# AdaLN-modulated transformer block with linear attention and lookup-table feed-forward weights

A Trainium2 kernel in raw Bass, and a series of changes to it. Each change is traced through the code, then its result is given.

The kernel handles eight groups of 512 rows (two batches of 2048), with one instruction queue per engine and explicit semaphores between the queues. Phase A (`stage_a`) has twelve slots per group. It projects keys, values and queries, forms positive features, and sums the key-value products per batch while the next group is normalised, transposed and modulated. In the same slots the vector engine turns feed-forward indices in `w_ffn` into table values, counted by `look`. Phase B (`stage_b`) applies attention, the gates and the feed-forward network. Side work such as modulation columns and attention matrices hangs in dictionaries keyed by slot, which `run(extra, o)` executes.

## The inputs

The reference program's inputs, by name, type and shape:

~~~text
L0_attn_hidden_states: float32 [2, 2048, 512]
L0_attn_q_w: float32 [512, 512]
L0_attn_q_b: float32 [512]
L0_attn_k_w: float32 [512, 512]
L0_attn_k_b: float32 [512]
L0_attn_v_w: float32 [512, 512]
L0_attn_v_b: float32 [512]
L0_attn_o_w: float32 [512, 512]
L0_attn_o_b: float32 [512]
L0_ffn_lut: float32 [16]
L0_ffn_gate_idx: int32 [1376, 512]
L0_ffn_up_idx: int32 [1376, 512]
L0_ffn_down_idx: int32 [512, 1376]
L0_c: float32 [2, 512]
L0_wmod: float32 [512, 3072]
~~~

## The kernel

This version passes the check below. Parts that the changes do not touch are left out, as marked.

~~~python
from contextlib import ExitStack
import concourse.bass as bass
from concourse import mybir
ALU = mybir.AluOpType
ACT = mybir.ActivationFunctionType
AX = mybir.AxisListType
F32 = mybir.dt.float32
F16 = mybir.dt.float16
U32 = mybir.dt.uint32
I32 = mybir.dt.int32
RMAX = bass.bass_isa.ReduceOp.max
P = 128
BATCHES, SEQ, HID = 2, 2048, 512
HEADS = 16
HEAD = HID // HEADS
INTER = 1376
TABLE = 16
KC = HID // P
GROUP = 512
TILES = GROUP // P
GROUPS = BATCHES * SEQ // GROUP
PER_BATCH = SEQ // GROUP
FC = -(-INTER // P)
TAIL = INTER - (FC - 1) * P
OUTS = 2 * TILES + KC
LN_EPS = 1e-5
ATTN_EPS = 1e-6
EXPONENT, MAGNITUDE = 0x7F800000, 0x7FFFFFFF
PARTS = 3
PIECES = FC * PARTS
LOOK_0, LOOK_PAIR, LOOK_5, LOOK_6, LOOK_7 = 5, 7, 4, 3, 3
LOOK_A = LOOK_0 + 2 * LOOK_PAIR + LOOK_5 + LOOK_6 + LOOK_7
LOOK_B0 = PIECES - LOOK_A
LOOK_STEPS = [
    ("bit", "m1", 2, None, 0), ("bit", "m2", 4, None, 0), ("ones", "m0", None, None, 0),
    ("leaf", "b", 1, None, 3), ("leaf", "r", 0, None, 3), ("leaf", "c", 2, None, 3), ("leaf", "d", 3, None, 3),
    ("pick", "r", "m1", "b", 5), ("pick", "c", "m1", "d", 7), ("leaf", "b", 4, None, 8), ("leaf", "d", 5, None, 9),
    ("pick", "r", "m2", "c", 9), ("pick", "b", "m1", "d", 11), ("leaf", "c", 6, None, 12), ("leaf", "d", 7, None, 13),
    ("bit", "m0", 8, None, 15), ("pick", "c", "m1", "d", 15), ("pick", "b", "m2", "c", 17),
    ("pick", "r", "m0", "b", 18), ("store", None, "r", None, 19),
]
LOOK_BUFS = ("r", "b", "c", "d", "m0", "m1", "m2")
STEPS = len(LOOK_STEPS)
C_MAX, C_AMAX, C_POW, C_INV = 0, 8, 16, 24
S_K, S_V, S_Q, S_H1, S_H2, S_LUT, S_M0, S_M1 = range(8)
C_SPLIT, C_INV_K, C_INV_V, C_INV_Q, C_NEG_Q, C_INV_G, C_HID, C_INV_D, C_INV_O, C_TMP = 32, 33, 34, 35, 36, 37, 38, 39, 40, 42
def adaln_kernel(nc, x, qwT, qb, kwT, kb, vwT, vb, owT, ob, lut, gateT, upT, downT, cT, wmod, out):
    with ExitStack() as ctx:
        def sb(name, shape, dt):
            return ctx.enter_context(nc.sbuf_tensor(name, shape, dt))
        def sem(name):
            return ctx.enter_context(nc.semaphore(name))
        def part(arena, start, dt, *dims):
            n = 1
            for d in dims:
                n *= d
            words = n * (2 if dt == F16 else 4) // 4
            v = arena[:, start:start + words]
            if dt != U32:
                v = v.bitcast(dt)
            if len(dims) == 2:
                v = v.rearrange("p (a b) -> p a b", a=dims[0])
            elif len(dims) == 3:
                v = v.rearrange("p (a b c) -> p a b c", a=dims[0], b=dims[1])
            elif len(dims) == 4:
                v = v.rearrange("p (a b c d) -> p a b c d", a=dims[0], b=dims[1], c=dims[2])
            return v
        tile_w = KC * GROUP
        arena = sb("arena", [P, 4 * tile_w], U32)
# ... lines 70 to 76 left out
        ffn_idx = w_ffn[:, :].bitcast(I32).rearrange("p (j w k n) -> p j w k n", j=FC, w=PARTS, k=KC)
        look_buf = sb("look_buf", [P, len(LOOK_BUFS), GROUP], U32)
        look_flat = look_buf[:, :, :].rearrange("p a b -> p (a b)")
        raw = [part(w_ffn, i * tile_w, F32, KC, HID) for i in range(3)]
# ... lines 81 to 99 left out
        kp = part(shared, 2 * v_w, F32, 2, HID)
        k_t = part(shared, 2 * v_w + 2 * HID, F32, 1, HID)[:, 0]
        k_e = part(shared, 2 * v_w + 3 * HID, F32, 1, HID)[:, 0]
        q_e = part(shared, 2 * v_w + 4 * HID, F32, 1, HID)[:, 0]
# ... lines 104 to 136 left out
        bank = [ctx.enter_context(nc.psum_tensor(f"bank{i}", [P, HID], F32)) for i in range(8)]
        kv_bank = [bank[6 + i][:, 0:2 * (P + 1)].rearrange("p (k n) -> p k n", k=2) for i in range(2)]
        qp_dram = nc.dram_tensor("qp_dram", (GROUPS, P, KC * GROUP), F32, kind="Internal").ap()
        def sems(names):
            return (sem(n) for n in names.split())
# ... lines 142 to 174 left out
        def chunked(w, k=KC):
            return w.rearrange("(k p) n -> p k n", k=k)
        def flat(v):
            return v.rearrange("p k n -> p (k n)")
        def c1(i):
            return sc[:, bass.ds(i, 1)]
        def rows_of(j):
            return P if j < FC - 1 else TAIL
        def last_use(j):
            return j - 1 if j >= 2 else -j
        def wait_apart(eng, s, n):
            eng.wait_ge(s, n)
            eng.sem_inc(waited, 1)
        def run(extra, at):
            for piece in extra.get(at, ()):
                piece()
        XN_SLOT, XT_SLOT, M_LATE = 3, 5, 1
        ROW_BANK, COL_BANK = (4, 5, 0, 1), (7, 0)
        def primed(eng, pairs):
            for s, n in pairs:
                eng.sem_inc(s, n)
        @block.sync
        def _(sp):
# ... lines 198 to 200 left out
            def load_mod(m):
                sp.dma_start(mod_raw[m], chunked(wmod[:, m * HID:(m + 1) * HID])).then_inc(mod_in[m], 16)
# ... lines 203 to 216 left out
            def load_indices(j, s):
                m = rows_of(j)
                for w, src in ((0, gateT), (1, upT)):
                    sp.dma_start(ffn_idx[:, j, w, :, 0:m], chunked(src[:, j * P:j * P + m])).then_inc(s, 16)
                sp.dma_start(ffn_idx[0:m, j, 2].rearrange("p k n -> p (k n)"), downT[j * P:j * P + m, :]).then_inc(s, 16)
# ... lines 222 to 233 left out
            def stage_a(g, par, load):
                if load:
                    sp.wait_ge(xT_done, 4 * g + 4)
                    sp.dma_start(xg[:, par], xv[g + 2]).then_inc(x_in[par], 16)
                sp.wait_ge(qp_done, 4 * g + 8)
                sp.dma_start(qp_dram[g], flat(qp[:])).then_inc(qp_out, 16)
# ... lines 240 to 248 left out
            stage_a(6, 0, False)
            sp.wait_ge(proj_done, OUTS * 7 + 2 * OUTS)
            sp.wait_ge(qp_out, 16 + 16)
            sp.dma_start(flat(q0), qp_dram[0]).then_inc(q0_in, 16)
# ... lines 253 to 284 left out
        def _(pool):
            primed(pool, ((h_done, 4), (kp_done, 4), (qp_done, 4), (nmr_done, 2), (qn_done, 4), (h2_done, 4),
                          (nmr2_done, 2), (hid_done, FC), (y_done, 4)))
            step = [0]
            def link(ins):
                step[0] += 1
                ins.then_inc(pool_step, 1)
                pool.wait_ge(pool_step, step[0])
            link(pool.memset(ident[:], 0.0))
# ... lines 294 to 301 left out
            def all_max(n, count):
                pool.wait_ge(maxed, count)
                pool.partition_all_reduce(c1(C_AMAX + n), c1(C_MAX + n), P, RMAX).then_inc(reduced, 1)
                pool.wait_ge(reduced, count)
# ... lines 306 to 315 left out
            def norm_a(n):
                wait_apart(pool, xn_done, 4 * n)
                norm(n, stats_done, ve_done, rstd_done, nmr_done)
            def h_lo_a(n, par, c):
                pool.wait_ge(h_f_done, 4 * n + c + 5)
                pool.tensor_tensor(h[:, par, 1, c], h_f[:, c % 2], h[:, par, 0, c], ALU.subtract).then_inc(h_done, 1)
            def stage_a(g, par, more, extra={}, late=0):
                for o in range(OUTS):
                    if more and o == XN_SLOT:
                        norm_a(g + 1)
                    run(extra, o)
            def qn_lo(n, c):
                k = 4 * n + c + 1
                pool.wait_ge(qn_hi_done, k)
                pool.tensor_tensor(qn[:, 1, c], qn_f[:, c % 2], qn[:, 0, c], ALU.subtract).then_inc(qn_done, 1)
            def xob(n, par):
                wait_apart(pool, x_in[par], 64 + 16 * (n // 2 + 1))
                wait_apart(pool, obga_ready, n // PER_BATCH + 1)
                for t in range(TILES):
                    pool.tensor_tensor(xg[:, par, t], xg[:, par, t], obga[:, n // PER_BATCH], ALU.add).then_inc(xob_done, 1)
            def xn_b(n, par, rows):
                wait_apart(pool, xn_done, 4 * GROUPS)
                norm(n, stats2_done, ve2_done, rstd2_done, nmr2_done)
                wait_apart(pool, x2T_done, 4 * n + 4)
                for t in range(TILES):
                    pool.tensor_scalar(rows[:, t], xg[:, par, t], rstd[:, t:t + 1], nmr[:, t:t + 1],
                                       ALU.mult, ALU.add).then_inc(xn2_done, 1)
            def h_lo_b(n, par, c):
                pool.wait_ge(h2_f_done, 4 * n + c + 5)
                pool.tensor_tensor(h[:, par, 1, c], h_f[:, c % 2], h[:, par, 0, c], ALU.subtract).then_inc(h2_done, 1)
# ... lines 346 to 354 left out
            def h2_max():
                pool.wait_ge(xn_done, 4 * 1 + 4)
                all_max(S_H2, 6)
            def clear_tail():
                pool.wait_ge(cols_done, 2)
                pool.memset(w_ffn[:, (FC - 1) * PARTS * GROUP:PIECES * GROUP], 0).then_inc(consts, 1)
            pool.wait_ge(rows_in, 5 * 16)
            stage_a(0, 0, True, {4: [h2_max, clear_tail]})
            with pool.Fori(0, 2) as pair:
                for par in (1, 0):
                    stage_a(2 * pair + (2 - par), par, True)
            stage_a(5, 1, True)
            def m0_max():
                pool.wait_ge(xn_done, 4 * 7 + 4)
                pool.wait_ge(kp_done, 4 * 6 + 3 + 4)
                pool.wait_ge(k_read, 4 * 6 + 4)
                all_max(S_M0, 7)
            stage_a(6, 0, True, {6: [m0_max]}, M_LATE)
            stage_a(7, 1, False, {2: [lambda: xob(0, 0)], 5: [lambda: qn_lo(0, 0)], 6: [lambda: qn_lo(0, 1)],
                                  8: [lambda: qn_lo(0, 2)], 9: [lambda: qn_lo(0, 3), lambda: xn_b(0, 0, xg[:, 1])]})
            for c in range(KC):
                h_lo_b(0, 0, c)
            def hid_lo(g, j):
                m, i = rows_of(j), j % 2
                pool.wait_ge(hid_hi_done, FC * g + j + 1)
                pool.tensor_tensor(hid[0:m, i, 1], hid_f[0:m, i], hid[0:m, i, 0], ALU.subtract).then_inc(hid_done, 1)
            def stage_b(g, par, more, load, extra={}):
                n, np = g + 1, 1 - par
                before = {1: [lambda: qn_lo(n, 0)], 2: [lambda: qn_lo(n, 1)], 3: [lambda: qn_lo(n, 2), lambda: xob(n, np)],
                          4: [lambda: qn_lo(n, 3)], 9: [lambda: h_lo_b(n, np, 1)], 10: [lambda: h_lo_b(n, np, 3)]}
                after = {6: [lambda: xn_b(n, np, xn2)], 8: [lambda: h_lo_b(n, np, 0)], 9: [lambda: h_lo_b(n, np, 2)]}
                for j in range(FC):
                    if more:
                        run(before, j)
                    hid_lo(g, j)
                    if more:
                        run(after, j)
                    run(extra, j)
                for t in range(TILES):
                    pool.wait_ge(y_read, 4 * g + t + 5)
                    pool.tensor_tensor(xg[:, par, t], xg[:, par, t], y_t[:, t % 2], ALU.add).then_inc(y_done, 1)
            def m1_max():
                pool.wait_ge(h2_done, 4 * 2 + 4 + 1)
                all_max(S_M1, 8)
            stage_b(0, 0, True, True)
            stage_b(1, 1, True, True, {8: [m1_max]})
            with pool.Fori(0, 2) as pair:
                for par in range(2):
                    stage_b(2 * pair + (2 + par), par, True, True)
            stage_b(6, 0, True, False)
            stage_b(7, 1, False, False)
        @block.scalar
        def _(act):
            primed(act, ((h_f_done, 4), (k_pos, 4), (q_read, 4), (z_read, 4), (h2_f_done, 4),
                         (silu_g_done, 1)))
            act.wait_ge(c_in, 16)
            act.activation(silu_c, ct, ACT.Silu).then_inc(silu_done, 1)
            def h_chunk(par, c, h_f_sem, scale, bias):
                act.activation(h[:, par, 0, c], bank[c % 2][:], ACT.Identity, bias=bias, scale=scale)
                act.activation(h_f[:, c % 2], bank[c % 2][:], ACT.Identity, bias=bias, scale=scale).then_inc(h_f_sem, 1)
            def h_a(n, par, c):
                b = n // PER_BATCH
                act.wait_ge(xT_done, 4 * n + c + 1)
                act.wait_ge(h_done, 4 * n + c + 3)
                if c == 0:
                    act.wait_ge(proj_done, OUTS * n + OUTS)
                h_chunk(par, c, h_f_done, modm[:, 0, c, bass.ds(b, 1)], modm[:, 1, c, bass.ds(b, 1)])
            def v_out(g, t):
                act.wait_ge(proj_done, OUTS * g + 2 * t + 2 + 2 * OUTS)
                act.wait_ge(kv_done, 4 * g + t + 3)
                act.activation(v_one[:, t % 2, :, 0:P],
                               bank[2 + (2 * t + 1) % 4][:].rearrange("p (k n) -> p k n", k=KC),
                               ACT.Copy, scale=c1(C_INV_V)).then_inc(v_read, 1)
            def k_acts(g, t):
                act.wait_ge(k_read, 4 * g + t + 1)
                act.wait_ge(kp_done, 4 * g + t + 4)
                act.wait_ge(kv_done, 4 * g + t + 3)
                act.activation(k_e, k_t, ACT.Relu, scale=-1.0).then_inc(k_neg, 1)
                act.activation(kp[:, t % 2], k_t, ACT.Relu).then_inc(k_pos, 1)
                act.wait_ge(k_neg, 4 * g + t + 1)
                act.activation(k_e, k_e, ACT.Exp, scale=-1.0).then_inc(k_act, 1)
            def q_acts(g, c):
                act.wait_ge(proj_done, OUTS * g + 2 * TILES + c + 1 + 2 * OUTS)
                act.wait_ge(qp_done, 4 * g + c + 4)
                if c == 0:
                    act.wait_ge(qp_out, 16 * g + 16)
                src = bank[2 + c]
                act.activation(q_e, src[:], ACT.Relu, bias=qb_neg[:, c:c + 1], scale=c1(C_NEG_Q)).then_inc(q_neg, 1)
                act.activation(qp[:, c], src[:], ACT.Relu, bias=qb_col[:, c:c + 1], scale=c1(C_INV_Q)).then_inc(q_read, 1)
                act.wait_ge(q_neg, 4 * g + c + 1)
                act.activation(q_e, q_e, ACT.Exp, scale=-1.0).then_inc(q_act, 1)
            def xn_a(n, par, t):
                if t == 0:
                    act.wait_ge(nmr_done, 2 * n + 4)
                act.activation(xg[:, par, t], xg[:, par, t], ACT.Identity, bias=nmr[:, t:t + 1],
                               scale=rstd[:, t:t + 1]).then_inc(xn_done, 1)
            def stage_a(g, par, more, extra={}, late=0):
                for o in range(OUTS):
                    if o < 2 * TILES and o % 2 == 1:
                        v_out(g, o // 2)
                        k_acts(g, o // 2)
                    if more and o == XN_SLOT:
                        for t in range(TILES):
                            xn_a(g + 1, 1 - par, t)
                    if o >= 2 * TILES:
                        q_acts(g, o - 2 * TILES)
                    if more and 0 <= o - late - XT_SLOT < KC:
                        h_a(g + 1, 1 - par, o - late - XT_SLOT)
                    run(extra, o)
            def qs_all(n, q, s, count):
                act.wait_ge(s, count)
                for c in range(KC):
                    act.activation(q[:, c], q[:, c], ACT.Copy,
                                   scale=ksq[:, bass.ds(n // PER_BATCH, 1), c]).then_inc(qs_done, 1)
            def den(n, c):
                k = 4 * n + c + 1
                act.wait_ge(z_done, k)
                act.wait_ge(qn_done, k + 2)
                act.activation(qn_f[:, c % 2], bank[c % 2][:], ACT.Copy, bias=ATTN_EPS / SEQ).then_inc(z_read, 1)
            def qn_hi(n, c):
                act.wait_ge(qn_f_done, 4 * n + c + 1)
                if c == 0:
                    act.wait_ge(o_done, 4 * n + 4)
                act.activation(qn[:, 0, c], qn_f[:, c % 2], ACT.Copy).then_inc(qn_hi_done, 1)
            def h_b(n, par, c):
                b = n // PER_BATCH
                act.wait_ge(x2T_done, 4 * n + c + 5)
                act.wait_ge(h2_done, 4 * n + c + 3)
                if c == 0:
                    act.wait_ge(up_done, FC * n + FC)
                h_chunk(par, c, h2_f_done, modm[:, 2, c, bass.ds(b, 1)], modm[:, 3, c, bass.ds(b, 1)])
            def row_out(i):
                act.wait_ge(rows_done, i + 1)
                act.activation((ga_row, gb_row)[i // 2][:, i % 2], bank[ROW_BANK[i]][:], ACT.Copy).then_inc(rows_read, 1)
            act.wait_ge(nmr_done, 4)
            for t in range(TILES):
                act.activation(xg[:, 0, t], xg[:, 0, t], ACT.Identity, bias=nmr[:, t:t + 1],
                               scale=rstd[:, t:t + 1]).then_inc(xn_done, 1)
            act.wait_ge(h1_ready, 1)
            for c in range(KC):
# ... lines 495 to 510 left out
            def silu_gate(g, j):
                m = rows_of(j)
                act.wait_ge(gate_done, FC * g + j + 1)
                act.wait_ge(hid_f_done, FC * g + FC + last_use(j))
                act.activation(silu_g[0:m, j % 2], bank[6][0:m], ACT.Silu, scale=c1(C_INV_G)[0:m]).then_inc(silu_g_done, 1)
            def hid_hi(g, j):
                m, i = rows_of(j), j % 2
                act.wait_ge(hid_f_done, FC * g + j + 1 + FC)
                act.wait_ge(down_done, FC * g + FC + last_use(j))
                act.activation(hid[0:m, i, 0], hid_f[0:m, i], ACT.Copy).then_inc(hid_hi_done, 1)
            def stage_b(g, par, more, load):
                n, np = g + 1, 1 - par
# ... lines 523 to 544 left out
        def _(dve):
            primed(dve, ((kv_read, 2), (look, STEPS), (hid_f_done, FC), (y_read, 4)))
            step = [0]
            def link(ins):
                step[0] += 1
                ins.then_inc(dve_step, 1)
                dve.wait_ge(dve_step, step[0])
            def pow2(n):
                link(dve.tensor_scalar(c1(C_TMP), c1(C_AMAX + n), 1e-30, None, ALU.max))
                bits = c1(C_TMP).bitcast(U32)
                link(dve.tensor_scalar(c1(C_POW + n).bitcast(U32), bits, EXPONENT, None, ALU.bitwise_and))
                link(dve.tensor_scalar(c1(C_INV + n).bitcast(U32), bits, EXPONENT, EXPONENT,
                                       ALU.bitwise_and, ALU.bitwise_xor))
            def absmax(src, n):
                axis = {1: AX.X, 2: AX.XY, 3: AX.XYZ}[len(src.shape) - 1]
                dve.tensor_reduce(c1(C_MAX + n), src, axis, ALU.max, apply_absolute_value=True).then_inc(maxed, 1)
# ... lines 561 to 569 left out
            def inverse(col, n):
                link(dve.scalar_tensor_tensor(c1(col), c1(C_POW + S_H1), 2.0 ** -23, c1(C_POW + n), ALU.mult, ALU.mult))
            def mod_columns(s, n):
                src = bank[COL_BANK[s // 2]][:, 0:2 * KC * BATCHES].rearrange("p (s k b) -> p s k b", s=2, k=KC)
                dve.tensor_scalar(mods[:, s], src[:, 0], 1.0, None, ALU.add)
                link(dve.tensor_scalar(mods[:, s + 1], src[:, 1], 1.0, 0.0, ALU.mult, ALU.add))
                absmax(mods[:, s:s + 2], n)
            def mod_scale(s, n):
                pow2(n)
                link(dve.tensor_scalar(c1(C_SPLIT), c1(C_INV + n), 2.0 ** 8, None, ALU.mult))
                link(dve.tensor_scalar(modm[:, s:s + 2].rearrange("p a b c -> p (a b c)"),
                                       mods[:, s:s + 2].rearrange("p a b c -> p (a b c)"), c1(C_SPLIT), None, ALU.mult))
            def stats_a(n, par):
                dve.wait_ge(x_in[par], 16 * (n // 2 + 1))
                dve.wait_ge(nmr_done, 2 * n + 2)
                for t in range(TILES):
                    dve.bn_stats(stats[:, t], xg[:, par, t]).then_inc(stats_raw, 1)
                for t in range(TILES):
                    wait_apart(dve, stats_raw, 4 * n + t + 1)
                    dve.bn_aggr(mv[:, t], stats[:, t]).then_inc(stats_done, 1)
# ... lines 590 to 599 left out
            pow2(S_LUT)
            link(dve.tensor_scalar(c1(C_SPLIT), c1(C_INV + S_LUT), 2.0 ** 13, None, ALU.mult))
            link(dve.tensor_scalar(lut_s, lut_f, c1(C_SPLIT), None, ALU.mult))
            link(dve.tensor_copy(tab_h[:, :, 0], lut_s))
            link(dve.tensor_tensor(tab_h[:, :, 1], lut_s, tab_h[:, :, 0], ALU.subtract))
# ... lines 605 to 608 left out
            absmax(raw[0], S_K)
            weight(0, S_K, 2, C_INV_K)
            dve.wait_ge(cols_done, 1)
            mod_columns(0, S_H1)
            dve.wait_ge(reduced, 3)
            mod_scale(0, S_H1)
            inverse(C_INV_K, S_K)
            dve.sem_inc(h1_ready, 1)
            dve.wait_ge(raw_in[1], 16)
# ... lines 618 to 622 left out
            weight(2, S_Q, 5, C_INV_Q)
            link(dve.tensor_scalar(c1(C_NEG_Q), c1(C_INV_Q), -1.0, None, ALU.mult))
            dve.wait_ge(rows_in, 5 * 16)
            link(dve.tensor_scalar(qb_neg[:], qb_col[:], -1.0, None, ALU.mult))
            dve.sem_inc(q_ready, 1)
            def h2_columns():
                dve.wait_ge(cols_done, 2)
                mod_columns(2, S_H2)
            def h2_scales():
                dve.wait_ge(reduced, 6)
                mod_scale(2, S_H2)
                e_l, e_h, r_l, r_h = c1(C_POW + S_LUT), c1(C_POW + S_H2), c1(C_INV + S_LUT), c1(C_INV + S_H2)
                link(dve.scalar_tensor_tensor(c1(C_INV_G), e_l, 2.0 ** -23, e_h, ALU.mult, ALU.mult))
                link(dve.scalar_tensor_tensor(c1(C_HID), r_l, 2.0 ** -34, r_h, ALU.mult, ALU.mult))
                link(dve.tensor_tensor(c1(C_TMP), e_l, e_h, ALU.mult))
                link(dve.tensor_tensor(c1(C_TMP + 1), c1(C_TMP), c1(C_TMP), ALU.mult))
                link(dve.scalar_tensor_tensor(c1(C_INV_D), c1(C_TMP + 1), 2.0 ** -5, e_l, ALU.mult, ALU.mult))
            def clamp(row, temps):
                sign, size = (temps[:, i].bitcast(U32) for i in range(2))
                link(dve.tensor_scalar(sign.bitcast(F32), row, 0.0, None, ALU.is_ge))
                link(dve.tensor_scalar(size, row.bitcast(U32), MAGNITUDE, None, ALU.bitwise_and))
                link(dve.tensor_scalar(sign.bitcast(F32), sign.bitcast(F32), 2.0, -1.0, ALU.mult, ALU.add))
                link(dve.scalar_tensor_tensor(row, size.bitcast(F32), 0.25, sign.bitcast(F32), ALU.max, ALU.mult))
            def look_step(p, wide, i, done):
                kind, dst, a, b, need = LOOK_STEPS[i]
                words = w_ffn[:, bass.ds(p * GROUP, GROUP * (2 if wide else 1))]
                def buf(k):
                    k = LOOK_BUFS.index(k)
                    return look_wide[k] if wide else look_buf[:, k]
                if done + need:
                    dve.wait_ge(look, done + need)
                if kind == "bit":
                    ins = dve.tensor_scalar(buf(dst), words, a, None, ALU.bitwise_and)
                elif kind == "ones":
                    ins = dve.tensor_scalar(buf(dst).bitcast(I32), words.bitcast(I32), 31, 31,
                                            ALU.logical_shift_left, ALU.arith_shift_right)
                elif kind == "leaf":
                    ins = dve.tensor_scalar(buf(dst), buf("m0"), tab_x[:, a:a + 1], tab[:, 2 * a:2 * a + 1],
                                            ALU.bitwise_and, ALU.bitwise_xor)
                elif kind == "store":
                    ins = dve.tensor_copy(words, buf(a))
                else:
                    ins = dve.copy_predicated(buf(dst), buf(a), buf(b))
                ins.then_inc(look, 1)
            def in_twos(first, pieces):
                return [(first + p, p + 1 < pieces) for p in range(0, pieces, 2)]
            def lookup(units, before, share, shares):
                total = len(units) * STEPS
                if share == 0:
                    dve.wait_ge(look, before)
                    dve.sem_clear(look)
                for i in range(total * share // shares, total * (share + 1) // shares):
                    p, wide = units[i // STEPS]
                    look_step(p, wide, i % STEPS, i // STEPS * STEPS)
            def k_bias(g, t):
                dve.wait_ge(proj_done, OUTS * g + 2 * t + 1 + 2 * OUTS)
                dve.wait_ge(k_pos, 4 * g + t + 4)
                dve.scalar_tensor_tensor(k_t, bank[2 + 2 * t % 4][:], c1(C_INV_K), kb_row[:], ALU.mult, ALU.add).then_inc(k_read, 1)
            def kp_out(g, t):
                dve.wait_ge(k_act, 4 * g + t + 1)
                dve.tensor_tensor(kp[:, t % 2], k_e, kp[:, t % 2], ALU.add).then_inc(kp_done, 1)
            def qp_sum(g, c):
                dve.wait_ge(q_act, 4 * g + c + 1)
                dve.tensor_tensor(qp[:, c], q_e, qp[:, c], ALU.add).then_inc(qp_done, 1)
            def h_lo_a(n, par, c):
                dve.wait_ge(h_f_done, 4 * n + c + 5)
                dve.tensor_tensor(h[:, par, 1, c], h_f[:, c % 2], h[:, par, 0, c], ALU.subtract).then_inc(h_done, 1)
            def kv_sum(g):
                dve.wait_ge(kv_done, 4 * g + 8)
                for i in range(2):
                    acc = kv[:, g // PER_BATCH, 2 * i:2 * i + 2]
                    dve.wait_ge(kv_read, 2 * g + i + 1)
                    dve.tensor_tensor(acc, acc, kv_bank[i], ALU.add).then_inc(kv_read, 1)
            def stage_a(g, par, more, look=None, extra={}, late=0):
                if more:
                    stats_a(g + 1, 1 - par)
                for o in range(OUTS):
                    if o < 2 * TILES and o % 2 == 1:
                        k_bias(g, o // 2)
                    if o in (2, 4, 6, 8):
                        kp_out(g, o // 2 - 1)
                    if o > 2 * TILES:
                        qp_sum(g, o - 2 * TILES - 1)
                    if more and 0 <= o - late - XT_SLOT - 1 < KC:
                        h_lo_a(g + 1, 1 - par, o - late - XT_SLOT - 1)
                    run(extra, o)
                    if o == OUTS - 2:
                        kv_sum(g)
                    if look:
                        units, before, share, shares = look
                        lookup(units, before, share + o, shares)
                qp_sum(g, KC - 1)
            def m_att(b):
                link(dve.tensor_scalar(ksq[:, b], kv[:, b, :, P], 1.0 / SEQ, None, ALU.mult))
                link(dve.tensor_scalar(krec[:], kv[:, b, :, P], 1e-30, None, ALU.max))
                link(dve.reciprocal(krec[:], krec[:]))
                for c in range(KC):
                    a = kv[:, b, c, 0:P]
                    link(dve.scalar_tensor_tensor(a, a, krec[:, c:c + 1], vb_row[:, c * P:(c + 1) * P], ALU.mult, ALU.add))
                    link(dve.tensor_tensor(a, a, same_head[:], ALU.mult))
                dve.sem_inc(att_done, 1)
            def m_attT(b):
                dve.wait_ge(attT_done, b + 1)
                dve.tensor_copy(att_T[b], bank[0][:].rearrange("p (k n) -> p k n", k=KC)).then_inc(attT_read, 1)
            def m_out(b, c):
                dve.wait_ge(m_done, b * KC + c + 1)
                dve.tensor_tensor(m_full[:, b * KC + c], bank[(c + 1) % 2][:], ga_row[:, b], ALU.mult).then_inc(m_read, 1)
            def m_max(b):
                dve.wait_ge(m_read, b * KC + KC)
                absmax(m_full[:, b * KC:b * KC + KC], S_M0 + b)
            def m_scale(b):
                dve.wait_ge(reduced, 7 + b)
                pow2(S_M0 + b)
                link(dve.tensor_scalar(c1(C_SPLIT), c1(C_INV + S_M0 + b), 2.0 ** 13, None, ALU.mult))
                link(dve.tensor_scalar(c1(C_INV_O + b), c1(C_POW + S_M0 + b), 2.0 ** -29, None, ALU.mult))
            def m_cut(b, c):
                c = b * KC + c
                link(dve.tensor_scalar(m_tmp[b], m_full[:, c], c1(C_SPLIT), None, ALU.mult))
                link(dve.tensor_copy(m_split[:, c, 0], m_tmp[b]))
                link(dve.tensor_tensor(m_split[:, c, 1], m_tmp[b], m_split[:, c, 0], ALU.subtract))
            def o_bias(b):
                link(dve.tensor_tensor(obga[:, b], obga[:, b], ga_row[:, b], ALU.mult))
                dve.sem_inc(obga_ready, 1)
            def qn_full(n, q, c):
                k = 4 * n + c + 1
                dve.wait_ge(z_read, k + 4)
                dve.reciprocal(qn_f[:, c % 2], qn_f[:, c % 2]).then_inc(rec_done, 1)
                dve.wait_ge(rec_done, k)
                dve.scalar_tensor_tensor(qn_f[:, c % 2], q[:, c], 2.0 ** 15, qn_f[:, c % 2],
                                         ALU.mult, ALU.mult).then_inc(qn_f_done, 1)
            def x1_tile(n, par, t):
                k = 4 * n + t + 1
                dve.wait_ge(o_done, k + 4)
                dve.wait_ge(xob_done, k)
                dve.scalar_tensor_tensor(xg[:, par, t], bank[t % 2][:], c1(C_INV_O + n // PER_BATCH), xg[:, par, t],
                                         ALU.mult, ALU.add).then_inc(x1_done, 1)
                dve.wait_ge(x1_done, k)
                if t == 0:
                    dve.wait_ge(nmr2_done, 2 * n + 2)
                dve.bn_stats(stats[:, t], xg[:, par, t]).then_inc(stats2_raw, 1)
                wait_apart(dve, stats2_raw, k)
                dve.bn_aggr(mv[:, t], stats[:, t]).then_inc(stats2_done, 1)
            dve.wait_ge(idx_first, 6 * 16)
            pair_steps = -(-LOOK_PAIR // 2) * STEPS
            stage_a(0, 0, True, (in_twos(0, LOOK_0), STEPS, 0, OUTS), {3: [h2_columns], 5: [h2_scales]})
            steps_0 = -(-LOOK_0 // 2) * STEPS
            dve.wait_ge(look, steps_0)
            dve.sem_inc(look, pair_steps - steps_0)
            dve.wait_ge(idx_rest, (FC - 2) * 3 * 16)
            with dve.Fori(0, 2) as pair:
                units = in_twos(LOOK_PAIR * pair + LOOK_0, LOOK_PAIR)
                for par in (1, 0):
                    stage_a(2 * pair + (2 - par), par, True, (units, pair_steps, (1 - par) * OUTS, 2 * OUTS))
            dve.wait_ge(rows_read, 4)
            stage_a(5, 1, True, (in_twos(LOOK_0 + 2 * LOOK_PAIR, LOOK_5), pair_steps, 0, OUTS),
                    {0: [lambda: clamp(ga_row[:, 0], hid_f)], 6: [lambda: m_att(0)], 11: [lambda: m_attT(0)]})
            dve.wait_ge(look, LOOK_5 // 2 * STEPS)
            dve.sem_inc(looked, 1)
            first_6 = LOOK_A - LOOK_7 - LOOK_6
            stage_a(6, 0, True, ([(first_6 + p, False) for p in range(LOOK_6)], LOOK_5 // 2 * STEPS, 0, OUTS),
                    {3: [lambda: m_out(0, 0), lambda: m_out(0, 1)],
                     4: [lambda: m_out(0, 2), lambda: m_out(0, 3)], 5: [lambda: m_max(0)], 6: [lambda: o_bias(0)],
                     8: [lambda: m_scale(0)], 9: [lambda: m_cut(0, 0)], 10: [lambda: m_cut(0, 1)], 11: [lambda: m_cut(0, 2)]}, M_LATE)
            def look_7(*shares):
                for share in shares:
                    lookup([(first_6 + LOOK_6 + p, False) for p in range(LOOK_7)], LOOK_6 * STEPS, share, OUTS)
            stage_a(7, 1, False, extra={
                0: [lambda: m_cut(0, 3), lambda: look_7(0, 1), lambda: dve.sem_inc(m_ready, 1)], 1: [lambda: look_7(2, 3)],
                2: [lambda: qn_full(0, q0, 0)], 4: [lambda: qn_full(0, q0, 1)], 6: [lambda: qn_full(0, q0, 2)],
                8: [lambda: qn_full(0, q0, 3), lambda: look_7(4, 5)],
                9: [lambda: x1_tile(0, 0, 0), lambda: look_7(6), lambda: x1_tile(0, 0, 1), lambda: look_7(7),
                    lambda: x1_tile(0, 0, 2), lambda: x1_tile(0, 0, 3)]})
            look_7(8, 9, 10)
            def hid_full(g, j):
                m, i = rows_of(j), j % 2
                k = FC * g + j + 1
                dve.wait_ge(silu_g_done, k + 1)
                dve.wait_ge(up_done, k + 2 * FC)
                dve.wait_ge(hid_done, FC * g + FC + last_use(j))
                dve.scalar_tensor_tensor(hid_f[0:m, i], bank[7][0:m], c1(C_HID)[0:m], silu_g[0:m, i],
                                         ALU.mult, ALU.mult).then_inc(hid_f_done, 1)
            def y_tile(g, t):
                k = 4 * g + t + 1
                dve.wait_ge(y_done, k + 2)
                dve.scalar_tensor_tensor(y_t[:, t % 2], bank[2 + t][:], c1(C_INV_D), gb_row[:, g // PER_BATCH],
                                         ALU.mult, ALU.mult).then_inc(y_read, 1)
            def look_b(share):
                lookup([(PIECES - LOOK_B0 + p, False) for p in range(LOOK_B0)], LOOK_7 * STEPS, share, FC - 3)
            def stage_b(g, par, more, load, looks=False, extra={}, early={}):
                n, np = g + 1, 1 - par
                before = {5: [lambda: x1_tile(n, np, 1)], 6: [lambda: x1_tile(n, np, 3)]}
                after = {0: [lambda: qn_full(n, qp, 0)], 1: [lambda: qn_full(n, qp, 1)], 2: [lambda: qn_full(n, qp, 2)],
                         3: [lambda: qn_full(n, qp, 3)], 4: [lambda: x1_tile(n, np, 0)], 5: [lambda: x1_tile(n, np, 2)]}
                for j in range(FC):
                    if more:
                        run(before, j)
                    run(early, j)
                    hid_full(g, j)
                    if more:
                        run(after, j)
                    run(extra, j)
                    if looks and j < FC - 2:
                        if j:
# ... lines 826 to 842 left out
            stage_b(0, 0, True, True, True, {
                6: [lambda: clamp(ga_row[:, 1], y_t), lambda: o_bias(1)], 7: [lambda: clamp(gb_row[:, 0], y_t)],
                8: [lambda: clamp(gb_row[:, 1], y_t)]})
            stage_b(1, 1, True, True, extra={
                2: [lambda: m_att(1)], 6: [lambda: m_attT(1)], 7: [lambda: m_out(1, 2), lambda: m_out(1, 3), lambda: m_max(1)],
                8: [lambda: m_scale(1)], 9: [lambda: m_cut(1, 0), lambda: m_cut(1, 1)],
# ... lines 849 to 856 left out
        def _(pe):
# ... lines 858 to 866 left out
            def turn(src, c, done):
                for t in range(TILES):
                    last = pe.transpose(bank[c % 2][:, t * P:(t + 1) * P], src[:, t, c * P:(c + 1) * P], ident[:])
                last.then_inc(done, 1)
            def xT_a(n, par, c):
                if c == 0:
                    pe.wait_ge(xn_done, 4 * n + 4)
                pe.wait_ge(h_f_done, 4 * n + c + 3)
                turn(xg[:, par], c, xT_done)
            def out_a(g, par, o):
# ... lines 877 to 880 left out
                elif o % 2 == 0:
                    pe.wait_ge(k_read, 4 * g + (o - 4) // 2 + 1)
                else:
                    pe.wait_ge(v_read, 4 * g + (o - 5) // 2 + 1)
# ... lines 885 to 889 left out
                else:
                    c = o - 2 * TILES
                    pairs = [((whi[:, 2, k, c * P:(c + 1) * P], wlo[:, 2, k, c * P:(c + 1) * P]), (hi, lo))
                             for k, (hi, lo) in enumerate(h_chunks)]
                three(bank[2 + o % 4][:], pairs).then_inc(proj_done, 1)
            def kv_a(g, t):
                pe.wait_ge(kp_done, 4 * g + t + 5)
# ... lines 897 to 904 left out
                last.then_inc(kv_done, 1)
            def stage_a(g, par, more, extra={}, late=0, first=False):
                for o in range(OUTS):
                    if first and o in (0, 1, 2 * TILES):
                        pe.wait_ge(w_split, min(o + 1, 3))
                    out_a(g, par, o)
                    if first and o == 3:
                        pe.wait_ge(maxed, 3)
                    if o in (3, 5, 7, 9):
                        kv_a(g, (o - 3) // 2)
                    if more and 0 <= o - late - XT_SLOT < KC:
                        xT_a(g + 1, 1 - par, o - late - XT_SLOT)
                    run(extra, o)
# ... lines 918 to 926 left out
            def m_prod(b, c):
# ... lines 928 to 934 left out
                elif c > 1:
                    pe.wait_ge(m_read, b * KC + c - 1)
                pe.matmul(bank[(c + 1) % 2][:], att_T[b][:, c], owt[b][:, c], start=True, stop=True).then_inc(m_done, 1)
            def z_piece(n, q, c):
                pe.wait_ge(qs_done, 4 * n + c + 1)
                if c < 2:
                    pe.wait_ge(h2_f_done, 4 * n + c + 3)
                else:
                    pe.wait_ge(z_read, 4 * n + c + 3)
                pe.matmul(bank[c % 2][:], same_head[:], q[:, c], start=True, stop=True).then_inc(z_done, 1)
            def o_piece(n, t):
                b = n // PER_BATCH
# ... lines 947 to 953 left out
                pairs = [((qn[:, 0, c, t * P:(t + 1) * P], qn[:, 1, c, t * P:(t + 1) * P]),
                          (m_split[:, b * KC + c, 0], m_split[:, b * KC + c, 1])) for c in range(KC)]
                three(bank[t % 2][:], pairs).then_inc(o_done, 1)
            def t_piece(n, rows, c):
                if c == 0:
# ... lines 959 to 973 left out
            def row(i, s):
                pe.wait_ge(mod_in[s], 16)
                for k in range(KC):
                    last = pe.matmul(bank[ROW_BANK[i]][:], silu_cr[:, k, i % 2], mod_raw[s][:, k],
                                     start=(k == 0), stop=(k == KC - 1))
                last.then_inc(rows_done, 1)
# ... lines 980 to 990 left out
            def row_b(b):
                pe.wait_ge(h_f_done, 4 + 3 + b)
                row(2 + b, 5)
            def columns_b():
                pe.wait_ge(rows_read, 3)
                columns(2, 4)
# ... lines 997 to 1002 left out
            stage_a(6, 0, True, {3: [lambda: m_prod(0, 0), lambda: m_prod(0, 1)],
                                 4: [lambda: m_prod(0, 2), lambda: m_prod(0, 3)], 5: [lambda: pe.wait_ge(m_read, KC)]}, M_LATE)
            stage_a(7, 1, False, {0: [lambda: pe.wait_ge(h_f_done, 4 * 8 + 4)],
                                  2: [lambda: z_piece(0, q0, 0), lambda: z_piece(0, q0, 1)],
# ... lines 1007 to 1010 left out
            def gate_up(g, par, j, w, dst):
                m = rows_of(j)
                pairs = [((ffn[:, j, w, k, 0:m, 0], ffn[:, j, w, k, 0:m, 1]), (h[:, par, 0, k], h[:, par, 1, k]))
                         for k in range(KC)]
                return three(dst[0:m], pairs)
            def gate(g, par, j):
                if j == 0:
                    pe.wait_ge(h2_done, 4 * g + 8)
                pe.wait_ge(silu_g_done, FC * g + j + 1)
                gate_up(g, par, j, 0, bank[6]).then_inc(gate_done, 1)
            def up(g, par, j):
                pe.wait_ge(hid_f_done, FC * g + FC + j)
                gate_up(g, par, j, 1, bank[7]).then_inc(up_done, 1)
            def down(g, j, tilewise=False):
                m, i = rows_of(j), j % 2
# ... lines 1026 to 1074 left out
_INS = ["x", "qwT", "qb", "kwT", "kb", "vwT", "vb", "owT", "ob", "lut", "gateT", "upT", "downT", "cT", "wmod"]
def kernel(**inputs):
# ... lines 1077 to 1080 left out
    def t(name):
        return np.ascontiguousarray(np.asarray(inputs[name]).T)
    def a(name):
        return np.ascontiguousarray(np.asarray(inputs[name]))
# ... lines 1085 to 1093 left out
    for name in _INS:
        arrays[f"in_{name}"] = laid[name]
        args.append(nc.dram_tensor(f"in_{name}", laid[name].shape, _mybir.dt.from_np(laid[name].dtype),
                                   kind="ExternalInput").ap())
    args.append(nc.dram_tensor("out_0", laid["x"].shape, _mybir.dt.float32, kind="ExternalOutput").ap())
# ... lines 1099 to 1102 left out
~~~

## The check

Each version is built for the chip and then run in the instruction-level simulator with its race detector on. The run must end, and the outputs must be finite and agree with the reference within bounds. A version can fail by a data race (a PSUM bank conflict among them), a semaphore race, a deadlock, NaN or inf, wrong values, a read of memory that it has not written, or a refusal by the build. The simulator fills memory that was never written with NaN and refuses most reads of bytes that still belong to an earlier tile.

## Change 1, to the kernel above

~~~diff
--- before.py
+++ after.py
@@ -697,6 +697,7 @@
                 if more:
                     stats_a(g + 1, 1 - par)
                 for o in range(OUTS):
+                    run(extra, o)
                     if o < 2 * TILES and o % 2 == 1:
                         k_bias(g, o // 2)
                     if o in (2, 4, 6, 8):
~~~

This adds a call of `run(extra, o)` at the top of each `o` iteration in the vector engine's `stage_a`, ahead of `k_bias`, and keeps the existing call later in the iteration. Two things are to be checked: whether each count of `maxed` that `all_max` waits for stands for the `absmax` it is meant to follow, and whether `o_bias` multiplies `obga` by `ga_row` exactly once per batch.

`all_max(S_H2, 6)`, `all_max(S_M0, 7)` and `all_max(S_M1, 8)` rise by one, one `absmax` per count. Group 0 passes `{3: [h2_columns], 5: [h2_scales]}`, and both calls of `run` find key 3. `h2_columns` ends in an `absmax`, so `maxed` reaches 7 before `m_max(0)` has run, and 7 no longer stands for it. Group 6 holds `o_bias(0)` under key 6, so `obga[:, 0]` would be multiplied by `ga_row[:, 0]` twice.

Slot 3 of group 0 is the first doubled key, so it fails before either of these matters. The first `mod_columns(2, S_H2)` ends with an `absmax` that reads `mods[:, 2:4]` and raises only `maxed`. Next comes `k_bias(0, 1)`, waiting for `proj_done` 27 and for `k_pos` 5, which `k_acts(0, 0)` raises after slot 1's `k_bias`. The second `mod_columns` waits for `cols_done` 2, already reached, and its `dve.tensor_scalar(mods[:, s], ...)` overwrites `mods[:, 2]`. None of these waits covers the reduction, and a later place in the queue does not show that the reduction is complete: the write races with the read.

Verdict: it fails with a data race.

Result: the version failed with a data race.

~~~text
RaceCondition: Single-core race (core 0)
WRITE(look_buf) without proper synchronization with prior op READ(look_buf) which is DVE instruction #89, but this WRITE is only synchronized with DVE instructions through #88.
Prior Instruction I-2857 : DVE TensorReduce wait:S[dve_step]>=37 out=[dt.float32@sc_set+4:[[44, 128], [1, 1]]] in=[dt.float32@look_buf_set+3104:[[3584, 128], [8, 2], [2, 4], [1, 2]]] op=AluOpType.max axis=AxisListType.XYZ apply_absolute_value=True  update:S[maxed]++1
[cut]
~~~

## Change 2, to the kernel above

~~~diff
--- before.py
+++ after.py
@@ -32,14 +32,13 @@
 LOOK_A = LOOK_0 + 2 * LOOK_PAIR + LOOK_5 + LOOK_6 + LOOK_7
 LOOK_B0 = PIECES - LOOK_A
 LOOK_STEPS = [
-    ("bit", "m1", 2, None, 0), ("bit", "m2", 4, None, 0), ("ones", "m0", None, None, 0),
-    ("leaf", "b", 1, None, 3), ("leaf", "r", 0, None, 3), ("leaf", "c", 2, None, 3), ("leaf", "d", 3, None, 3),
-    ("pick", "r", "m1", "b", 5), ("pick", "c", "m1", "d", 7), ("leaf", "b", 4, None, 8), ("leaf", "d", 5, None, 9),
-    ("pick", "r", "m2", "c", 9), ("pick", "b", "m1", "d", 11), ("leaf", "c", 6, None, 12), ("leaf", "d", 7, None, 13),
-    ("bit", "m0", 8, None, 15), ("pick", "c", "m1", "d", 15), ("pick", "b", "m2", "c", 17),
-    ("pick", "r", "m0", "b", 18), ("store", None, "r", None, 19),
+    ("bit", "m1", 2, None, 0), ("bit", "m2", 4, None, 0), ("bit", "m3", 8, None, 0), ("ones", "m0", None, None, 0),
+    ("leaf", "b", 1, None, 4), ("leaf", "w", 0, None, 4), ("leaf", "c", 2, None, 4), ("leaf", "d", 3, None, 4),
+    ("pick", "w", "m1", "b", 6), ("pick", "c", "m1", "d", 8), ("leaf", "b", 4, None, 9), ("leaf", "d", 5, None, 10),
+    ("pick", "w", "m2", "c", 10), ("pick", "b", "m1", "d", 12), ("leaf", "c", 6, None, 13), ("leaf", "d", 7, None, 14),
+    ("pick", "c", "m1", "d", 16), ("pick", "b", "m2", "c", 17), ("pick", "w", "m3", "b", 18),
 ]
-LOOK_BUFS = ("r", "b", "c", "d", "m0", "m1", "m2")
+LOOK_BUFS = ("m3", "b", "c", "d", "m0", "m1", "m2")
 STEPS = len(LOOK_STEPS)
 C_MAX, C_AMAX, C_POW, C_INV = 0, 8, 16, 24
 S_K, S_V, S_Q, S_H1, S_H2, S_LUT, S_M0, S_M1 = range(8)
@@ -647,6 +646,8 @@
                 kind, dst, a, b, need = LOOK_STEPS[i]
                 words = w_ffn[:, bass.ds(p * GROUP, GROUP * (2 if wide else 1))]
                 def buf(k):
+                    if k == "w":
+                        return words
                     k = LOOK_BUFS.index(k)
                     return look_wide[k] if wide else look_buf[:, k]
                 if done + need:
@@ -659,8 +660,6 @@
                 elif kind == "leaf":
                     ins = dve.tensor_scalar(buf(dst), buf("m0"), tab_x[:, a:a + 1], tab[:, 2 * a:2 * a + 1],
                                             ALU.bitwise_and, ALU.bitwise_xor)
-                elif kind == "store":
-                    ins = dve.tensor_copy(words, buf(a))
                 else:
                     ins = dve.copy_predicated(buf(dst), buf(a), buf(b))
                 ins.then_inc(look, 1)
@@ -769,7 +768,7 @@
             dve.wait_ge(look, steps_0)
             dve.sem_inc(look, pair_steps - steps_0)
             dve.wait_ge(idx_rest, (FC - 2) * 3 * 16)
-            with dve.Fori(0, 2) as pair:
+            for pair in range(2):
                 units = in_twos(LOOK_PAIR * pair + LOOK_0, LOOK_PAIR)
                 for par in (1, 0):
                     stage_a(2 * pair + (2 - par), par, True, (units, pair_steps, (1 - par) * OUTS, 2 * OUTS))
~~~

This builds the lookup result directly in `w_ffn`, replaces buffer `r` with a mask `m3`, drops the store step, renumbers the waits and unrolls the vector engine's pair loop. Two things are to be checked: whether all reads of a piece's indices finish before leaf `w` overwrites `words`, and whether each new `need` count covers the steps whose buffers that step reads or overwrites.

Steps 0 to 3 read a piece's indices from `words`: three `bit` steps into `m1`, `m2`, `m3`, and `ones` into `m0`. Step 5, `("leaf", "w", 0, None, 4)`, is the first to write `words`, and it waits for `look` at `done + 4`, the four readers. Later steps read masks, buffers, the table columns in `tab` and `tab_x`, and `w` itself.

Step n brings `look` to `done` + n + 1. The leaves at 4 to 7 need `m0`, count 4. The picks at 8 and 9 need `w` (6) and `d` (8). Leaves 10 and 11 overwrite `b` and `d` after those picks, 9 and 10. Picks 12 and 13 need `c` (10) and `d` (12). Leaves 14 and 15 overwrite `c` and `d` after them, 13 and 14. Picks 16, 17, 18 each wait for the step before. A next unit's steps wait at least for `done`, and share 0 waits for `before`.

With `STEPS` 19, group 0 leaves 57, `sem_inc` adds 19, and 76 is `pair_steps`. The unrolled passes visit groups 1 to 4 with pieces from 5 and from 12.

Verdict: it passes the check.

Result: the version passed the check.

## Change 3, to the kernel above

~~~diff
--- before.py
+++ after.py
@@ -769,7 +769,7 @@
             dve.wait_ge(look, steps_0)
             dve.sem_inc(look, pair_steps - steps_0)
             dve.wait_ge(idx_rest, (FC - 2) * 3 * 16)
-            with dve.Fori(0, 2) as pair:
+            for pair in range(2):
                 units = in_twos(LOOK_PAIR * pair + LOOK_0, LOOK_PAIR)
                 for par in (1, 0):
                     stage_a(2 * pair + (2 - par), par, True, (units, pair_steps, (1 - par) * OUTS, 2 * OUTS))
@@ -782,7 +782,7 @@
             stage_a(6, 0, True, ([(first_6 + p, False) for p in range(LOOK_6)], LOOK_5 // 2 * STEPS, 0, OUTS),
                     {3: [lambda: m_out(0, 0), lambda: m_out(0, 1)],
                      4: [lambda: m_out(0, 2), lambda: m_out(0, 3)], 5: [lambda: m_max(0)], 6: [lambda: o_bias(0)],
-                     8: [lambda: m_scale(0)], 9: [lambda: m_cut(0, 0)], 10: [lambda: m_cut(0, 1)], 11: [lambda: m_cut(0, 2)]}, M_LATE)
+                     8: [lambda: m_scale(0)], 9: [lambda: m_cut(0, 0)], 10: [lambda: m_cut(0, 1)], 11: [lambda: m_cut(0, 2)]})
             def look_7(*shares):
                 for share in shares:
                     lookup([(first_6 + LOOK_6 + p, False) for p in range(LOOK_7)], LOOK_6 * STEPS, share, OUTS)
~~~

This unrolls the vector engine's pair loop in Python and drops `M_LATE` from its `stage_a(6, ...)`, so `h_lo_a` runs one slot earlier there. Two things are to be checked: whether the unrolled loop issues the same groups, slices and semaphore counts, and whether `h_f_done` can reach each count `h_lo_a` awaits without needing later vector work, with the scalar and tensor engines keeping `M_LATE`.

`pair` takes 0 and 1 and `par` 1 then 0, so `2 * pair + (2 - par)` gives groups 1, 2, 3, 4, and `in_twos` starts at pieces 5 and 12. Seven pieces make four units, 80 steps. `look` enters at 60 + 20, is cleared, and climbs to 80 for the second pass and again for group 5. The unrolled body issues the same slices and counts.

`h_lo_a(7, 1, c)` now sits in vector slot 6 + c and awaits `h_f_done` 33 + c, raised by `h_a` in scalar slot 6 + c. Ahead of `xT_a`, the tensor engine needs `m_read` 4 from vector slot 4, and `kv_a` needs `kp_done` 30, 31, 32 from slots 4, 6, 8. Scalar slot 7 needs `k_read` 28 from `k_bias(6, 3)`, ahead of `h_lo_a` in vector slot 7. Scalar slot 8 needs `h_done` 33, from vector slot 6. Scalar slot 9 needs `qp_done` 29 from `qp_sum(6, 0)`, ahead of `h_lo_a` in vector slot 9. Each count comes from vector work queued earlier, so no circle closes.

Verdict: it passes the check.

Result: the version passed the check.
